# A change to a kernel

A Trainium2 kernel in raw Bass. Each change is traced through the code before it is run; then its result is given, and at the end why.

## The inputs

From the reference program:

~~~python
kernel_name = 'mk_xattn_ffn_d2_seqx_r8_a384c8'
~~~

The reference program's inputs, by name, type and shape:

~~~text
x: float32 [4, 256, 128]
ctx_1024: float32 [4, 64, 128]
L0_xattn_Wq: float32 [128, 128]
L0_xattn_bq: float32 [128]
L0_xattn_Wk: float32 [128, 128]
L0_xattn_bk: float32 [128]
L0_xattn_Wv: float32 [128, 128]
L0_xattn_bv: float32 [128]
L0_xattn_Wo: float32 [128, 128]
L0_xattn_bo: float32 [128]
L0_ffn_gate_w: float32 [8, 128]
L0_ffn_lb_bias: float32 [8]
L0_ffn_w1: float32 [8, 128, 128]
L0_ffn_w2: float32 [8, 128, 128]
L0_ffn_cfc: float32 [128, 128]
L0_ffn_cproj: float32 [128, 128]
L1_xattn_Wk1: float32 [16, 128, 8]
L1_xattn_Wv1: float32 [16, 128, 8]
L1_xattn_Wq1: float32 [16, 128, 8]
L1_xattn_Wo1: float32 [128, 128]
L1_xattn_bo1: float32 [128]
L1_xattn_Wk2: float32 [16, 128, 8]
L1_xattn_Wv2: float32 [16, 128, 8]
L1_xattn_Wq2: float32 [16, 128, 8]
L1_xattn_Wo2: float32 [128, 128]
L1_xattn_bo2: float32 [128]
L1_xattn_Wf: float32 [128, 128]
L1_xattn_bf: float32 [128]
L1_xattn_g1: float32 [128]
L1_xattn_b1: float32 [128]
L1_xattn_g2: float32 [128]
L1_xattn_b2: float32 [128]
L1_xattn_g3: float32 [128]
L1_xattn_b3: float32 [128]
L1_ffn_w_router: float32 [128, 8]
L1_ffn_w_up: float32 [7, 128, 512]
L1_ffn_w_gate: float32 [7, 128, 512]
L1_ffn_w_down: float32 [7, 512, 128]
L1_ffn_ws_up: float32 [128, 512]
L1_ffn_ws_gate: float32 [128, 512]
L1_ffn_ws_down: float32 [512, 128]
~~~

## The kernel

This version passes the check below. Parts that the changes do not touch are left out, as marked.

~~~python
from contextlib import ExitStack
import numpy as np
import concourse.bass as bass
import concourse.mybir as mybir
ALU = mybir.AluOpType
ACT = mybir.ActivationFunctionType
F32 = mybir.dt.float32
F16 = mybir.dt.float16
BF16 = mybir.dt.bfloat16
U32 = mybir.dt.uint32
I32 = mybir.dt.int32
AX_X = mybir.AxisListType.X
P = 128
B, S, SC = 4, 256, 64
H, D = 16, 8
G, T = 2, 4
GT = T * P
QUADS, SLOT = 4, 32
E0 = 9
E1, HID, CH = 8, 512, 4
NEG = -1.0e30
DV = D + 1
NPV = 3
ROWS = ["bv", "bo", "bo1", "g1", "b1", "bo2", "g2", "b2", "bf", "g3", "b3"]
CONST = {"ident": 0, "tri_q": 128, "tri_k": 256, "signs": 384, "iota": 390, "heads": 398, "experts": 414,
         "over": 422, "before": 425, "jump": 489, "home": 497, "nth": 505, "part": 508}
NCONST = 518
ROUTED, SPILL = 7, 3
TILES = ROUTED + SPILL
SLOTS = TILES * P
TILE_ORDER = [0, 1, 2, 7, 3, 4, 5, 8, 6, 9]
NOWHERE = 4096.0
PIECE = 3 * HID
WEIGHTS = {}
# ... lines 35 to 40 left out
WEIGHTS["up0"] = (1, 0)
FIRST1 = 4
PIECES = FIRST1 + E1
USED = [1280, 1152, 1280, 1408] + [PIECE] * E1
LAST = {0: 3, 1: 15, 2: 3}
GROUP_LEAD = 0.8
TABLE_LOAD = 1.3
LOAD = 5.0
ARRIVES = {"ctx": 4.5, ("split", 0): 5.5, "split": 14.0, ("ln_stats", "x0"): 8.0, "bo_add": 10.0, "kbs_zero": 7.0}
PRESSING = {'add0': 214, 'add1': -426, 'back': 211, 'bias': 30, 'bo_add': -82, 'ctx': 1, 'down0': 95, 'down1': -335, 'downr': 745, 'gate0': 403, 'gate1': 1006, 'hi1': -19, 'kblocks': 964, 'kbs_zero': -156, 'ln_norm': 183, 'ln_stats': 695, 'lo1': 990, 'masks0': -4, 'masks1': -20, 'max': 108, 'negmax': 741, 'onehot': -88, 'onehot_t': -859, 'out_norm': 111, 'plow': 1008, 'plow_pool': -341, 'pv': 253, 'rank': 1257, 'scores': 108, 'sort_low': 3, 'split': -40, 'split_low': -286, 'spots': -649, 'spread': 470, 'square': 749, 'stack': 104, 'turn': 681, 'up0': 139, 'up1': -542, 'vctx': 249, 'xsplit': -69}
SHARED = 6
HOP = 0.17
def steps():
    after = {}
    def chain(seq, *first):
        prev = list(first)
        for e in seq:
            after.setdefault(e, []).extend(prev)
            prev = [e]
        return prev[0]
    def also(e, *before):
        after[e].extend(before)
    ctx = chain([("split", 0), ("ctx",), ("bias",)])
    k0 = chain([("stack", "k0", 0, j) for j in range(QUADS)], ctx)
    masks0 = chain([("masks0",)], ctx)
    masks1 = chain([("masks1",)], masks0)
# ... lines 67 to 73 left out
    def attention(a, g, k, q):
        before, line = [k, q], []
        if a == 1:
            before += [masks1, room]
        for b in (2 * g, 2 * g + 1):
            if a == 1:
                before = [chain([("kblocks", 1, b)], *before)]
                if b >= 2:
                    also(("kblocks", 1, b), ("scores", 1, b - 2, 15))
            before = [chain([("max", a, b, u) for u in range(12 if a == 1 else 4)] + [("negmax", a, b)], *before)]
            line += [(a, b, u) for u in range(LAST[a] + 1)]
        for i, s in enumerate(line):
            chain([("scores", *s), plow(*s), ("pv", *s)])
            also(("scores", *s), ("negmax", a, s[1]), masks0)
            if i:
                for kind in ("scores", "pv"):
                    also((kind, *s), (kind, *line[i - 1]))
            if i >= 2:
                also(plow(*s), plow(*line[i - 2]))
            if s[2] == LAST[a]:
                chain([("out_norm", a, s[1])], ("pv", *s))
            if s[2] == 0:
                also(("pv", *s), ("square", "v1", g) if a == 1 else ("vctx", a))
                if s[1] % 2:
                    also(("pv", *s), ("out_norm", a, s[1] - 1))
        return chain([("turn", f"o{a}", g), ("square", f"o{a}", g)], ("out_norm", a, 2 * g + 1))
    def normed(name, g, *first):
        return chain([("ln_stats", name, g), ("ln_norm", name, g), ("turn", name, g)], *first)
    def experts0(g, turned, spread):
        for k in range(E0):
            chain([("up0", g, k, 0), ("down0", g, k, 0)])
            also(("up0", g, k, 0), turned, ("split_low", 1, 2))
            if k:
                also(("up0", g, k, 0), ("up0", g, k - 1, 0), spread)
                also(("down0", g, k, 0), ("down0", g, k - 1, 0))
        return chain([("add0", g)], ("down0", g, E0 - 1, 0))
    def experts1(g, normed, turned):
        chain([("xsplit", g)], normed)
        gate = chain([("gate1", g), ("rank", g)], turned)
        spots = chain([("onehot", g)], gate, *[("back", 0, CH + TILES - 1)] * g)
        for j in range(3):
            for kind in ("sort_high", "sort_low"):
                chain([(kind, g, j)], spots, ("xsplit", g))
        chain([("spots", g)], gate)
        for s in range(TILES):
            chain([("onehot_t", g, s)], ("spots", g), *[(kind, g, j) for kind in ("sort_high", "sort_low") for j in range(3)])
        line = [(g, k) for k in range(CH + TILES)]
        for i, s in enumerate(line):
            shared = i < CH
            chain([("up1", *s), ("hi1", *s), ("lo1", *s), ("down1" if shared else "downr", *s)])
            if i:
                for kind in ("up1", "hi1"):
                    also((kind, *s), (kind, *line[i - 1]))
                also(("lo1", *s), *[("lo1", *x) for x in line[max(i - 2, 0):i]])
            if shared:
                also(("up1", *s), turned, ("split_low", FIRST1, 2))
                if i:
                    also(("down1", *s), ("down1", *line[i - 1]))
            else:
                tile = TILE_ORDER[i - CH]
                also(("up1", *s), *[(kind, g, tile // 4) for kind in ("sort_high", "sort_low")])
                also(("up1", *s), ("split_low", FIRST1 + 1 + tile if tile < ROUTED else PIECES - 1, 2))
                if i > CH:
                    also(("downr", *s), ("downr", *line[i - 1]))
                chain([("back", *s)], ("downr", *s), ("onehot_t", g, tile))
                also(("back", *s), ("back", *line[i - 1]) if i > CH else ("add1", g, 0))
        chain([("add1", g, 0)], ("down1", g, CH - 1))
        chain([("add1", g, 1)], ("back", *line[-1]))
    for g in range(G):
        chain([("bo_add", g)])
        e = normed("x0", g)
        e = chain([("stack", "q0", g, j) for j in range(QUADS)], e, ctx)
        e = attention(0, g, k0, e)
        also(e, ("bo_add", g))
        e = normed("x1", g, e)
        e = experts0(g, e, chain([("gate0", g), ("spread", g)], e))
        e = normed("x2", g, e)
        also(("ln_norm", "x2", g), ("vctx", 2))
        also(("turn", "x2", g), ("split_low", 2, 2))
        k = chain([("stack", "k1", g, j) for j in range(QUADS)], e)
        q = chain([("stack", "q1", g, j) for j in range(QUADS)], e)
        chain([("square", "v1", g)], e)
        e = attention(1, g, k, q)
        e = normed("a", g, e)
        e = chain([("stack", "q2", g, j) for j in range(QUADS)], e, k2)
        e = attention(2, g, k2, e)
        e = normed("c", g, e)
        e = chain([("square", "f", g), ("ln_stats", "f", g), ("ln_norm", "f", g)], e)
        e = normed("x3", g, e)
        experts1(g, ("ln_norm", "x3", g), e)
    return after
def plow(a, b, u):
    return ("plow" if u % 2 == 0 else "plow_pool", a, b, u)
def spill_of(g, k):
    tile = TILE_ORDER[k - CH] if k >= CH else 0
    return (tile - ROUTED) + SPILL * g if tile >= ROUTED else None
def spill_step(n):
    return (n // SPILL, CH + TILE_ORDER.index(ROUTED + n % SPILL))
def parts(e):
    k = e[0]
    if k == "stack":
        return [("pe", .4), ("act", .4), ("dve", 1.2)] if e[1] in ("k0", "k2") else [("pe", .7), ("act", .6), ("dve", .7)]
    if k == "scores":
        return [("pe", .46), ("act", .75 if e[1] == 1 else .95)]
    if k == "max":
        return [("pe", .43 if e[1] == 1 else .22), ("dve", .6)]
    if k == "split":
        return [("dve", .8 if e[1] else 2.3)]
    if k == "ln_norm":
        return [("dve", {"a": 2.6, "c": 3.2, "f": 4.3, "x3": 1.2}.get(e[1], 2.4))]
    if k == "plow":
        return [("dve", .65 if e[1] == 1 else .75)]
    if k == "up0":
        return [("pe", .87), ("act", 1.25), ("dve", .7)] if e[2] else [("pe", .65), ("act", .6), ("dve", .7)]
    return {"up1": [("pe", 1.35), ("act", .6), ("dve", .69)],
            "down0": [("pe", 1.)], "add0": [("dve", .7)], "spread": [("dve", .4), ("pe", .4), ("act", .6)], "down1": [("pe", .67)],
            "split_low": [("pool", 1.25)], "plow_pool": [("pool", .85 if e[1:2] == (1,) else 1.15)],
            "lo1": [("pool", 1.17)], "xsplit": [("act", .6), ("pool", 1.2)], "rank": [("pe", .5), ("dve", 3.3)],
            "onehot": [("dve", 2.4)], "sort_high": [("pe", .87), ("act", .6)], "sort_low": [("pe", .87), ("dve", .7)],
            "spots": [("pe", .25), ("act", .6)], "onehot_t": [("dve", .29)],
            "downr": [("pe", .67), ("act", .29), ("dve", .3)], "back": [("pe", .47)],
            "turn": [("pe", .95), ("act", .6), ("dve", 1.4 if e[1:2] in (("x1",), ("x3",)) else .69)], "square": [("pe", .75), ("dve", 1.35)],
            "negmax": [("dve", .6), ("pe", .3), ("act", .4)], "pv": [("pe", .25)], "out_norm": [("dve", .9)],
            "hi1": [("act", .62)], "add1": [("dve", 1.1 if e[2:] == (1,) else .7)], "ln_stats": [("dve", 1.28), ("pool", 1.5)],
            "kblocks": [("dve", 1.35)], "gate0": [("pe", 1.), ("dve", 4.2)], "gate1": [("pe", 1.), ("dve", 3.3)],
            "ctx": [("pe", .9), ("act", .3), ("dve", .8)], "vctx": [("pe", .7), ("dve", 2.)], "bias": [("dve", 2.1)],
            "masks0": [("dve", .6)], "masks1": [("dve", 1.4)], "kbs_zero": [("pool", 3.6)], "bo_add": [("pool", 1.2)]}[k]
def group(e):
    if e[0] in ("kblocks", "max", "negmax", "scores", "plow", "plow_pool", "pv", "out_norm"):
        return e[2] // 2
    if e[0] in ("gate0", "gate1", "spread", "up0", "up1", "hi1", "lo1", "down0", "down1", "add0", "add1", "bo_add",
                "xsplit", "rank", "onehot", "sort_high", "sort_low", "spots", "onehot_t", "downr", "back"):
        return e[1]
    return e[2] if e[0] != "split_low" and len(e) > 2 else 0
def reader(e):
    return 1 if e[0] in ("max", "scores", "up1", "gate0", "gate1", "rank") else len(parts(e)) - 1
def banks_of(e):
    if e[0] == "up1" or e[0] == "up0" and e[2]:
        return 2
    return int(e[0] in ("max", "scores", "up0", "ctx", "vctx", "stack", "turn", "square", "negmax", "gate0", "gate1",
                        "spread", "rank", "sort_high", "sort_low", "spots", "downr"))
def schedule():
    after = steps()
    stages = {e: parts(e) for e in after}
    behind, waiting = {e: [] for e in after}, {}
    for e, before in after.items():
# ... lines 220 to 226 left out
    for (kind, _), line in lines.items():
# ... lines 228 to 241 left out
    def longest(e):
        if e not in todo:
            whole, widest = sum(d + HOP for _, d in stages[e]), max(d for _, d in stages[e])
            todo[e] = max([longest(s) + (widest if e[0] == s[0] else whole)
                           for s in behind[e]], default=0.0)
        return todo[e]
# ... lines 248 to 251 left out
    first, taken = {}, {}
# ... lines 253 to 255 left out
    def kind_of(e):
        return e[0], len(stages[e])
    def urgency(e):
        return todo[e] - GROUP_LEAD * group(e) + PRESSING.get(e[0], 0) + PRESSING.get(e[:2], 0)
    def banks(e):
        known = [b for b in range(SHARED) if b not in holder or holder[b] in end]
        return sorted(known, key=lambda b: end[holder[b]] if b in holder else 0.0)[:banks_of(e)]
    def other_table(e):
        want = {"scores": "exp", "gate0": "exp", "gate1": "exp"}.get(e[0], "silu" if e[0] == "up1" else table)
        return want if want != table else None
# ... lines 266 to 325 left out
def order0(k):
    return E0 - 1 if k == 0 else k - 1
def order(n):
    return (E1 - 1 + n) % E1
def build(nc, x, ctx, const, weights, down0, qkbias, rows, gates, places, out):
    orders, _, bank = schedule()
    engines = ("pe", "act", "dve", "pool")
    nth = {}
    for kind in sorted({e[0] for n in engines for e in orders[n]}):
# ... lines 335 to 340 left out
        scores = [e for e in orders["pe"] if e[0] == "scores" and group(e) == g]
# ... lines 342 to 349 left out
    def down_before(g, k):
        return (down_mm[1], nth[("down1", g, k)]) if k < CH else (downr_mm, nth[("downr", g, k)])
    with ExitStack() as stk:
        def sb(name, shape, dt=F32):
            return stk.enter_context(nc.sbuf_tensor(name, shape, dt))
        def sem(name):
            return stk.enter_context(nc.semaphore(name))
# ... lines 357 to 375 left out
        which = sb("which", [P, G, 4], I32)
# ... lines 377 to 382 left out
        wraw = sb("wraw", [P, 2, PIECE])
        wh = sb("wh", [P, sum(USED)], F16)
        wl = sb("wl", [P, sum(USED)], F16)
        wd0 = sb("wd0", [P, E0 * P])
        X = sb("X", [P, G, T, P])
        copies = sb("copies", [P, 6, B * SC], F16)
        stat = sb("stat", [P, T, 6])
        mv = sb("mv", [P, 7 * G, T, 2])
        rstd = sb("rstd", [P, 7 * G, T])
        lnx = sb("lnx", [P, G, T, P])
        lni = sb("lni", [P, G, T, P])
        act = sb("act", [P, G, T, P])
        o_n = lnx
        tF = sb("tF", [P, G, GT])
        tH = sb("tH", [P, G, 2, GT], F16)
        tL = sb("tL", [P, G, 2, GT], F16)
        QS = sb("QS", [P, G, QUADS, GT], F16)
        T1 = sb("T1", [P, 2, GT], F16)
        kbs = sb("kbs", [P, 2, QUADS, 4, S], F16)
        KBX = sb("KBX", [P, QUADS, B, 4, SC], F16)
        VBX = [sb("VBXh", [P, 2, B, H // 2, 2 * DV], F16), sb("VBXl", [P, 2, B, H // 2, 2 * DV], F16)]
        VS = [sb("VSh", [P, G, T, H, DV], F16), sb("VSl", [P, G, T, H, DV], F16)]
        MX = sb("MX", [P, B, 2, H])
        MP = sb("MP", [P, B, 2, P], BF16)
        MT = sb("MT", [P, B, S], BF16)
# ... lines 408 to 423 left out
        KS = [hr[:, g].rearrange("p a k -> p (a k)").bitcast(F16).rearrange("p (j k) -> p j k", j=QUADS) for g in range(G)]
# ... lines 425 to 438 left out
        onehot = route[:].rearrange("p (t s) -> p t s", t=T)
        onehot_t = route[:].rearrange("p (s k) -> p s k", s=TILES)
        hid0 = [[pr[:, g, 0, :], pr[:, g, 1, :], prh[:, g, 0:2, :].rearrange("p a k -> p (a k)").bitcast(F32)] for g in range(G)]
        ps = [stk.enter_context(nc.psum_tensor(f"ps{i}", [P, GT], F32)) for i in range(8)]
        in_ctx, in_cst, in_x, in_small = sem("in_ctx"), sem("in_cst"), sem("in_x"), sem("in_small")
        in_w, in_wd0, out_done = [sem("in_w0"), sem("in_w1")], sem("in_wd0"), sem("out_done")
        zeroed, wpad_zero, xb_ready = sem("zeroed"), sem("wpad_zero"), sem("xb_ready")
        const_ready, bias_rows, bias_ready = sem("const_ready"), sem("bias_rows"), sem("bias_ready")
        ctx_turned, ctx_high, ctx_ready = sem("ctx_turned"), sem("ctx_high"), sem("ctx_ready")
        vctx_mm, vctx_ready = sem("vctx_mm"), sem("vctx_ready")
        w_high, w_ready = sem("w_high"), sem("w_ready")
        stack_mm, stack_high, stack_ready = sem("stack_mm"), sem("stack_high"), sem("stack_ready")
        ln_stat, ln_rstd, ln_done = sem("ln_stat"), sem("ln_rstd"), sem("ln_done")
        turn_mm, turn_first, turn_ready = sem("turn_mm"), sem("turn_first"), sem("turn_ready")
        kb_ready = sem("kb_ready")
        max_mm, max_read, neg_ready = sem("max_mm"), sem("max_read"), sem("neg_ready")
        neg_mm, negT_ready = sem("neg_mm"), sem("negT_ready")
        sc_mm, pr_ready, prh_ready, pv_done = sem("sc_mm"), sem("pr_ready"), sem("prh_ready"), sem("pv_done")
        prl_ready = {"plow": sem("prl_ready"), "plow_pool": sem("prl_ready_pool")}
        o_ready = sem("o_ready")
        sq_mm, sq_read = sem("sq_mm"), sem("sq_read")
        g0_mm, g0_lg, g0_exp, g0_ready = sem("g0_mm"), sem("g0_lg"), sem("g0_exp"), sem("g0_ready")
        g1_mm, g1_lg, g1_sub, g1_exp, g1_ready = sem("g1_mm"), sem("g1_lg"), sem("g1_sub"), sem("g1_exp"), sem("g1_ready")
# ... lines 462 to 474 left out
        dve_step, act_step, pool_step = sem("dve_step"), sem("act_step"), sem("pool_step")
# ... lines 476 to 479 left out
        def consts(name, n):
            return cst[:, CONST[name]:CONST[name] + n]
        def row(name):
            i = ROWS.index(name)
            return rowb[:, i * P:(i + 1) * P]
        def rows4(name):
            return row(name).unsqueeze(1).broadcast_to([P, T, P])
        def weight(piece, col):
            o = sum(USED[:piece]) + col
            return wh[:, o:o + P], wl[:, o:o + P]
        LN = {"x0": (X, lnx, 1e-5, None), "x1": (X, lnx, 1e-5, None), "x2": (X, lni, 1e-5, None),
              "a": (act, lnx, 1e-6, ("g1", "b1")), "c": (act, lnx, 1e-6, ("g2", "b2")),
              "f": (act, act, 1e-6, ("g3", "b3")), "x3": (X, lnx, 1e-5, None)}
        TURN = {"x0": (lnx, 0), "o0": (o_n, 1), "x1": (lnx, 0), "x2": (lni, 0), "o1": (o_n, 1),
                "a": (lnx, 0), "o2": (o_n, 1), "c": (lnx, 0), "x3": (lnx, 0)}
        STACK_OF = {"q0": "x0", "q1": "x2", "k1": "x2", "q2": "a"}
        SCALE = [float(D) ** -0.5, float(S) ** -0.5, float(SC) ** -0.5]
        last_unit = {0: 3, 1: 15, 2: 3}
        def make_low(engine, e):
            g, three, width = group(e), buffer3[e[1:]], GT if e[1] != 1 else S + P
            return engine.tensor_tensor(prl[:, g, three, 0:width], pr[:, g, buffer[("scores",) + e[1:]], 0:width],
                                        prh[:, g, three, 0:width], ALU.subtract)
        def make_hidden_low(engine, e):
            g, k = e[1:]
            return engine.tensor_tensor(hlo[:, g, k % NPV, :], hh[:, g, k % 2, :], hhi[:, g, k % NPV, :], ALU.subtract)
        def expert_weights(g, k):
            if k < CH:
                return [weight(FIRST1, HID * i + k * P) for i in range(3)]
            tile, n = TILE_ORDER[k - CH], spill_of(g, k)
            if n is None:
                return [[weight(FIRST1 + 1 + tile, HID * i + c * P) for c in range(CH)] for i in range(3)]
            w = spill_w[n % 2]
            return [[[w[:, a, HID * i + c * P:HID * i + (c + 1) * P] for a in range(2)] for c in range(CH)] for i in range(3)]
        block = stk.enter_context(nc.Block())
        @block.sync
        def _(sp):
            def piece(i):
                if i >= 2:
                    sp.wait_ge(w_ready, nth_split[i - 2])
                sp.dma_start(wraw[:, i % 2, 0:USED[i]], weights[:, sum(USED[:i]):sum(USED[:i + 1])]).then_inc(in_w[i % 2], 16)
            sp.dma_start(cx, ctx.rearrange("(t p) d -> p t d", p=P)).then_inc(in_ctx, 16)
            sp.dma_start(cst[:], const).then_inc(in_cst, 16)
            piece(0)
            sp.dma_start(X[:], x.rearrange("(g t p) d -> p g t d", g=G, p=P)).then_inc(in_x, 16)
            sp.wait_ge(zeroed, 1)
            for r in range(2):
                sp.dma_start(braw[r:r + 1, :, :], qkbias).then_inc(bias_rows, 16)
            sp.dma_start(rowb[:], rows.partition_broadcast(P)).then_inc(in_small, 16)
            sp.dma_start(wg[:], gates).then_inc(in_small, 16)
            piece(1)
            sp.dma_start(wd0[:], down0).then_inc(in_wd0, 16)
            for i in range(2, PIECES):
                piece(i)
            sp.wait_ge(vctx_mm, nth[("vctx", 2)])
            sp.wait_ge(stack_mm, nth[("stack", "k2", 0, QUADS - 1)])
            sp.dma_start(slots, places.partition_broadcast(P)).then_inc(in_slots, 16)
            sp.wait_ge(w_ready, nth_split[PIECES - 1])
            first = sum(USED[:FIRST1 + 1])
            for n in range(SPILL * G):
                g, k = spill_step(n)
                if n % SPILL == 0:
                    sp.wait_ge(which_ready, nth[("rank", g)])
                if n >= 2:
                    g_, k_ = spill_step(n - 2)
                    sp.wait_ge(downr_mm, nth[("downr", g_, k_)])
                r = sp.value_load(which[0:1, g, n % SPILL:n % SPILL + 1], min_val=0, max_val=(ROUTED - 1) * PIECE)
                for a, w in enumerate((wh, wl)):
                    sp.dma_start(spill_w[n % 2][:, a, :], w[:, bass.ds(r + first, PIECE)]).then_inc(in_spill[n % 2], 16)
            for g in range(G):
                sp.wait_ge(add_read, nth[("add1", g, 1)])
                sp.dma_start(out.rearrange("(g t p) d -> p g t d", g=G, p=P)[:, g], X[:, g]).then_inc(out_done, 16)
            sp.wait_ge(out_done, 16 * G)
        @block.gpsimd
        def _(pool):
            step = [0]
            def link(ins):
                step[0] += 1
                ins.then_inc(pool_step, 1)
                pool.wait_ge(pool_step, step[0])
            nc.gpsimd.memset(braw, 0.0).then_inc(zeroed, 1)
            nc.gpsimd.memset(KBX[:].bitcast(U32), 0).then_inc(zeroed, 1)
            nc.gpsimd.memset(neghalf[:], -0.5).then_inc(zeroed, 1)
            for v in VBX:
                nc.gpsimd.memset(v[:], 0.0).then_inc(zeroed, 1)
            nc.gpsimd.memset(MP[:], 0.0).then_inc(zeroed, 1)
            nc.gpsimd.memset(wpad[:], 0.0).then_inc(wpad_zero, 1)
            pool.wait_ge(zeroed, 6)
            nc.gpsimd.memset(VBX[0][0:64, :, :, :, D:DV], 1.0).then_inc(zeroed, 1)
            pool.wait_ge(zeroed, 7)
            nc.gpsimd.memset(VBX[0][64:128, :, :, :, D + DV:2 * DV], 1.0).then_inc(zeroed, 1)
            pool.wait_ge(zeroed, 8)
            nc.gpsimd.memset(VS[0][:, :, :, :, D:DV], 1.0).then_inc(zeroed, 1)
            nc.gpsimd.memset(VS[1][:, :, :, :, D:DV], 0.0).then_inc(zeroed, 1)
            for e in orders["pool"]:
                kind, n = e[0], nth[e]
                if kind == "ln_stats":
                    k = n - 1
                    pool.wait_ge(ln_stat, n)
                    link(nc.gpsimd.tensor_scalar(rstd[:, k, :], mv[:, k, :, 1], LN[e[1]][2], None, ALU.add))
                    nc.gpsimd.tensor_tensor(rstd[:, k, :], rstd[:, k, :], neghalf[:], ALU.pow).then_inc(ln_rstd, 1)
                elif kind == "kbs_zero":
                    for i in range(2):
                        nc.gpsimd.memset(kbs[:, i].bitcast(U32), 0).then_inc(zeroed, 1)
                elif kind == "bo_add":
                    pool.wait_ge(in_x, 16)
                    pool.wait_ge(in_small, 32)
                    nc.gpsimd.tensor_tensor(act[:, e[1]], X[:, e[1]], rows4("bo"), ALU.add).then_inc(xb_ready, 1)
                elif kind == "split_low":
                    _, i, j = e
                    pool.wait_ge(w_high, nth[("split", i)])
                    first, end = j * HID, min((j + 1) * HID, USED[i])
                    cols = slice(sum(USED[:i]) + first, sum(USED[:i]) + end)
                    nc.gpsimd.tensor_tensor(wl[:, cols], wraw[:, i % 2, first:end], wh[:, cols],
                                            ALU.subtract).then_inc(w_ready, 1)
                elif kind == "lo1":
                    pool.wait_ge(hi1_ready, nth[("hi1",) + e[1:]])
                    make_hidden_low(nc.gpsimd, e).then_inc(lo1_ready, 1)
                elif kind == "xsplit":
                    g = e[1]
                    pool.wait_ge(x_high, n)
                    nc.gpsimd.tensor_tensor(xhl[g][:, 1], lnx[:, g], xhl[g][:, 0], ALU.subtract).then_inc(x_ready, 1)
                elif kind == "plow_pool":
                    pool.wait_ge(prh_ready, nth[("scores",) + e[1:]])
                    make_low(nc.gpsimd, e).then_inc(prl_ready[kind], 1)
        @block.tensor
        def _(pe):
            emptied = {}
            split_seen = [0]
            def take(b, read_signal, value):
                if b in emptied:
                    pe.wait_ge(*emptied[b])
                emptied[b] = (read_signal, value)
            def need_piece(i):
                if i + 1 > split_seen[0]:
                    pe.wait_ge(w_ready, nth_split[i])
                    split_seen[0] = i + 1
            def split_mm(o, a, b, start=True, stop=True, **kw):
                nc.tensor.matmul(o, a[0], b[0], start=start, stop=False, **kw)
                nc.tensor.matmul(o, a[0], b[1], start=False, stop=False, **kw)
                return nc.tensor.matmul(o, a[1], b[0], start=False, stop=stop, **kw)
            pe.wait_ge(in_cst, 16)
            for e in orders["pe"]:
# ... lines 622 to 636 left out
                elif kind == "stack":
# ... lines 638 to 644 left out
                    else:
                        src, width = [tH[:, g, 0, :], tL[:, g, 0, :]], GT
                        if j == 0:
                            pe.wait_ge(turn_ready, nth[("turn", STACK_OF[name], g)])
                    take(bank[e][0], stack_ready, n)
                    biased = name in ("q0", "k0")
# ... lines 651 to 655 left out
                        mm = nc.tensor.matmul(o[:, 0:width], bsl[:, 0 if name == "q0" else 1, j * P:(j + 1) * P],
                                              ones[:, 0:width], start=False, stop=True)
                    mm.then_inc(stack_mm, 1)
                elif kind == "turn":
                    _, name, g = e
                    src = TURN[name][0]
                    if name[:1] == "o":
                        pe.wait_ge(o_ready, nth[("out_norm", int(name[1]), 2 * g + 1)])
                    else:
                        pe.wait_ge(ln_done, nth[("ln_norm", name, g)])
                    take(bank[e][0], turn_ready, n)
                    for t in range(T):
                        mm = nc.tensor.transpose(o[:, t * P:(t + 1) * P], src[:, g, t, :], ident)
                    mm.then_inc(turn_mm, 1)
                elif kind == "square":
                    _, name, g = e
                    slot = 1 if name[:1] == "o" else 0
                    need_piece(WEIGHTS[name][0])
                    pe.wait_ge(turn_ready, nth[("turn", {"v1": "x2", "f": "c"}.get(name, name), g)])
                    take(bank[e][0], sq_read, n)
                    for t in range(T):
# ... lines 677 to 679 left out
                elif kind == "max":
# ... lines 681 to 684 left out
                    if a != 1:
                        if u == 0:
                            pe.wait_ge(stack_ready, nth[("stack", f"q{a}", g, QUADS - 1)])
                            pe.wait_ge(stack_ready, nth[("stack", f"k{a}", 0, QUADS - 1)])
                        qt, half = u // 2, u % 2
                        for i in range(2):
# ... lines 691 to 693 left out
                    else:
                        if u == 0:
                            pe.wait_ge(kb_ready, nth[("kblocks", 1, b)])
                            pe.wait_ge(const_ready, 5)
                            pe.wait_ge(stack_ready, nth[("stack", "q1", g, QUADS - 1)])
                        kb = kbs[:, b % 2]
                        if u < 4:
# ... lines 701 to 717 left out
                elif kind == "scores":
                    _, a, b, u = e
                    g = b // 2
                    if u == 0:
                        pe.wait_ge(negT_ready, nth[("negmax", a, b)])
                        pe.wait_ge(const_ready, 5 if a == 1 else 3)
                    take(bank[e][0], prh_ready, n)
# ... lines 725 to 746 left out
                elif kind == "pv":
# ... lines 748 to 751 left out
                    if u == 0:
                        take(bank[e][0], o_ready, nth[("out_norm", a, b)])
                        if a == 1:
                            pe.wait_ge(sq_read, nth[("square", "v1", g)])
                        else:
                            pe.wait_ge(vctx_ready, a // 2 + 1)
# ... lines 758 to 832 left out
                        pe.wait_ge(sorted_low, nth[("sort_low", g, tile // 4)])
# ... lines 834 to 887 left out
                elif kind == "downr":
                    _, g, k = e
                    pe.wait_ge(lo1_ready, nth[("lo1", g, k)])
                    take(bank[e][0], y_ready, n)
                    w = expert_weights(g, k)[2]
# ... lines 893 to 897 left out
                elif kind == "back":
                    _, g, k = e
                    s = TILE_ORDER[k - CH]
                    pe.wait_ge(y_ready, nth[("downr", g, k)])
                    pe.wait_ge(onehot_t_ready, nth[("onehot_t", g, s)])
                    if k == CH:
                        take(bank[e][0], add_read, nth[("add1", g, 1)])
# ... lines 905 to 912 left out
        def _(sc):
            step = [0]
            for e in orders["act"]:
                kind, n = e[0], nth[e]
                src = ps[bank[e][0]] if e in bank else None
                if kind == "ctx":
                    sc.wait_ge(ctx_turned, 1)
                    nc.scalar.copy(cxs[0][:], src[:, 0:B * SC]).then_inc(ctx_high, 1)
                elif kind == "stack":
                    _, name, g, j = e
                    width = B * SC if name in ("k0", "k2") else GT
                    sc.wait_ge(stack_mm, n)
                    if n > 2:
                        sc.wait_ge(stack_ready, n - 2)
                    nc.scalar.activation(T1[:, n % 2, 0:width], src[:, 0:width], ACT.Copy,
                                         scale=sign[name[0] + "b"]).then_inc(stack_high, 1)
                elif kind == "turn":
                    _, name, g = e
                    sc.wait_ge(turn_mm, n)
                    dst = tF[:, g, :] if name in ("x1", "x3") else tH[:, g, TURN[name][1], :]
                    nc.scalar.copy(dst, src[:]).then_inc(turn_first, 1)
                elif kind == "negmax":
                    sc.wait_ge(neg_mm, n)
                    nc.scalar.copy(MT[:, e[2], :], src[:, 0:S]).then_inc(negT_ready, 1)
                elif kind == "scores":
                    _, a, b, u = e
                    g = b // 2
                    sc.wait_ge(sc_mm, n)
                    if e in low_before:
                        kind_before, nth_before = low_before[e]
                        sc.wait_ge(prl_ready[kind_before], nth_before)
                    width = GT if a != 1 else S + P
                    nc.scalar.activation(pr[:, g, buffer[e], 0:width], src[:, 0:width], ACT.Exp,
                                         scale=SCALE[a]).then_inc(pr_ready, 1)
                    if e in nth_pv_before:
                        sc.wait_ge(pv_done, nth_pv_before[e])
                    nc.scalar.activation(prh[:, g, buffer3[e[1:]], 0:width], src[:, 0:width], ACT.Exp,
                                         scale=SCALE[a]).then_inc(prh_ready, 1)
                elif kind == "gate0":
                    sc.wait_ge(g0_lg, n)
                    nc.scalar.activation(ex[:], lg[:], ACT.Exp, scale=-1.0).then_inc(g0_exp, 1)
                elif kind == "gate1":
                    sc.wait_ge(g1_sub, n)
                    nc.scalar.activation(ex[:], zz[:], ACT.Exp).then_inc(g1_exp, 1)
                elif kind == "spread":
                    sc.wait_ge(spread_mm, n)
                    nc.scalar.copy(wspread[e[1]], src[0:64, :]).then_inc(spread_ready, 1)
                elif kind == "up0":
                    _, g, k, _ = e
                    sc.wait_ge(up_mm[0], n)
                    if k >= 2:
                        sc.wait_ge(hid_ready[0], nth[(kind, g, k - 2, 0)])
                    h = hr[:, g, k % 2, :]
                    if k == 0:
                        nc.scalar.activation(h, src[:], ACT.Relu).then_inc(act_ready[0], 1)
                    else:
                        step[0] += 1
                        nc.scalar.activation(h, src[:], ACT.Relu).then_inc(act_step, 1)
                        sc.wait_ge(act_step, step[0])
                        nc.scalar.activation(h, h, ACT.Square).then_inc(act_ready[0], 1)
                elif kind == "up1":
                    g, k = e[1:]
                    sc.wait_ge(up_mm[1], n)
                    if k >= 2:
                        sc.wait_ge(hid_ready[1], nth[(kind, g, k - 2)])
                    nc.scalar.activation(hr[:, g, k % 2, :], ps[bank[e][1]][:], ACT.Silu).then_inc(act_ready[1], 1)
                elif kind == "hi1":
                    g, k = e[1:]
                    sc.wait_ge(hid_ready[1], nth[("up1",) + e[1:]])
                    if k >= NPV:
                        sc.wait_ge(*down_before(g, k - NPV))
                    nc.scalar.copy(hhi[:, g, k % NPV, :], hh[:, g, k % 2, :]).then_inc(hi1_ready, 1)
                elif kind == "xsplit":
                    g = e[1]
                    sc.wait_ge(ln_done, nth[("ln_norm", "x3", g)])
                    nc.scalar.copy(xhl[g][:, 0], lnx[:, g]).then_inc(x_high, 1)
                elif kind == "sort_high":
                    j = e[2]
                    width = min(GT, SLOTS - j * GT)
                    sc.wait_ge(sorted_high_mm, n)
                    nc.scalar.copy(xs[:, 0, j * GT:j * GT + width], src[:, 0:width]).then_inc(sorted_high, 1)
                elif kind == "spots":
                    sc.wait_ge(spots_mm, n)
                    nc.scalar.copy(spotsT[e[1]], src[:]).then_inc(spots_ready, 1)
                elif kind == "downr":
                    g, k = e[1:]
                    sc.wait_ge(downr_mm, n)
                    if k - CH >= 4:
                        sc.wait_ge(back_mm, nth[("back", g, k - 4)])
                    nc.scalar.copy(yhl[g][:, (k - CH) % 4, 0, :], src[:, 0:P]).then_inc(y_high, 1)
        @block.vector
        def _(dve):
            step = [0]
            def link(ins):
                step[0] += 1
                ins.then_inc(dve_step, 1)
                dve.wait_ge(dve_step, step[0])
# ... lines 1010 to 1016 left out
            for e in orders["dve"]:
                kind, n = e[0], nth[e]
                src = ps[bank[e][0]] if e in bank else None
                if kind == "bias":
# ... lines 1021 to 1023 left out
                    nc.vector.scalar_tensor_tensor(bsl, braw, sign["ba"], hi, ALU.mult,
                                                   ALU.add).then_inc(bias_ready, 1)
                elif kind == "masks0":
                    heads = cst[:, CONST["heads"]:CONST["heads"] + H].unsqueeze(2)
# ... lines 1028 to 1032 left out
                elif kind == "split":
# ... lines 1034 to 1038 left out
                    if i == 0:
                        dve.wait_ge(w_high, 1)
                        nc.vector.tensor_tensor(lo, raw, hi, ALU.subtract).then_inc(w_ready, 1)
                elif kind == "ctx":
                    dve.wait_ge(ctx_high, 1)
                    nc.vector.tensor_tensor(cxs[1][:], src[:, 0:B * SC], cxs[0][:], ALU.subtract).then_inc(ctx_ready, 1)
                    dve.wait_ge(ctx_ready, 1)
                    for i in range(2):
                        nc.vector.tensor_copy(cxt[i][:], cxs[i][:].rearrange("p (b k) -> p b k", b=B).unsqueeze(2)
                                              .broadcast_to([P, B, 2, SC])).then_inc(ctx_ready, 1)
                elif kind == "vctx":
                    dve.wait_ge(vctx_mm, n)
                    dve.wait_ge(zeroed, 10)
                    dve.wait_ge(in_small, 32)
                    if e[1] == 0:
                        link(nc.vector.tensor_tensor(vtmp.rearrange("p (b d) -> p b d", b=B),
# ... lines 1055 to 1082 left out
                elif kind == "turn":
# ... lines 1084 to 1087 left out
                    if name in ("x1", "x3"):
                        whole = tF[:, g, :]
                        link(nc.vector.tensor_copy(tH[:, g, slot, :], whole))
                    nc.vector.tensor_tensor(tL[:, g, slot, :], whole, tH[:, g, slot, :], ALU.subtract).then_inc(turn_ready, 1)
                elif kind == "kblocks":
                    b = e[2]
                    dve.wait_ge(zeroed, 12)
                    dve.wait_ge(stack_ready, nth[("stack", "k1", b // 2, QUADS - 1)])
                    if b >= 2:
                        dve.wait_ge(sc_mm, nth[("scores", 1, b - 2, 15)])
                    for h in range(4):
                        pp = slice(SLOT * h, SLOT * (h + 1))
                        ins = nc.vector.tensor_copy(kbs[pp, b % 2, :, h, :], KS[b // 2][pp, :, (b % 2) * S:(b % 2) * S + S])
                    ins.then_inc(kb_ready, 1)
                elif kind == "ln_stats":
# ... lines 1103 to 1106 left out
                    if name == "x2":
                        dve.wait_ge(added0, nth[("add0", g)])
                    if n > 1:
                        dve.wait_ge(ln_stat, n - 1)
                    for t in range(T):
                        ins = nc.vector.bn_stats(stat[:, t, :], from_[:, g, t, :])
                    link(ins)
                    for t in range(T):
                        ins = nc.vector.bn_aggr(mv[:, n - 1, t, :], stat[:, t, :])
                    ins.then_inc(ln_stat, 1)
                elif kind == "ln_norm":
                    _, name, g = e
                    from_, dst, _, affine = LN[name]
                    k = nth[("ln_stats", name, g)] - 1
                    dve.wait_ge(ln_rstd, k + 1)
                    for t in range(T):
                        ins = nc.vector.tensor_scalar(dst[:, g, t, :], from_[:, g, t, :], mv[:, k, t, 0:1], rstd[:, k, t:t + 1],
                                                      ALU.subtract, ALU.mult)
                    if affine:
                        link(ins)
                        link(nc.vector.tensor_tensor(dst[:, g], dst[:, g], rows4(affine[0]), ALU.mult))
                        ins = nc.vector.tensor_tensor(dst[:, g], dst[:, g], rows4(affine[1]), ALU.add)
                    if name == "f":
                        link(ins)
                        ins = nc.vector.tensor_tensor(X[:, g], X[:, g], act[:, g], ALU.add)
                    ins.then_inc(ln_done, 1)
                    dve.wait_ge(ln_done, n)
                elif kind == "max":
                    _, a, b, u = e
                    dve.wait_ge(max_mm, n)
                    if a != 1:
                        o, heads = MX[:, b, u // 2, 8 * (u % 2):8 * (u % 2) + 8], 8
                    elif u < 4:
                        o, heads = MX[:, b, 0, 4 * u:4 * u + 4], 4
                    else:
                        o, heads = MX[:, b, 1, 2 * (u - 4):2 * (u - 4) + 2], 2
                    nc.vector.tensor_reduce(o, src[:].rearrange("p (h k) -> p h k", h=heads), AX_X,
                                            ALU.max).then_inc(max_read, 1)
                elif kind == "negmax":
                    _, a, b = e
                    dve.wait_ge(max_read, nth[("max", a, b, 11 if a == 1 else 3)])
                    dve.wait_ge(zeroed, 10)
                    link(nc.vector.tensor_scalar(MP[:, b, :, 0:H], MX[:, b], -1.0, None, ALU.mult))
                    nc.vector.scalar_tensor_tensor(MP[:, b, :, H:2 * H], MX[:, b], -1.0, MP[:, b, :, 0:H], ALU.mult,
                                                   ALU.subtract).then_inc(neg_ready, 1)
                elif kind == "plow":
                    dve.wait_ge(prh_ready, nth[("scores",) + e[1:]])
                    make_low(nc.vector, e).then_inc(prl_ready[kind], 1)
                elif kind == "out_norm":
                    _, a, b = e
                    g = b // 2
                    dve.wait_ge(pv_done, nth[("pv", a, b, last_unit[a])])
                    v = ps[SHARED + g][:, 0:2 * H * DV].rearrange("p (q h d) -> p q h d", q=2, d=DV)
                    if n > 1:
# ... lines 1161 to 1167 left out
                elif kind == "square":
# ... lines 1169 to 1171 left out
                    if name == "o0":
                        dve.wait_ge(xb_ready, nth[("bo_add", g)])
                        ins = nc.vector.tensor_tensor(X[:, g], y, act[:, g], ALU.add)
                    elif name == "v1":
# ... lines 1176 to 1189 left out
                elif kind == "gate0":
# ... lines 1191 to 1214 left out
                    link(nc.vector.reciprocal(r2[:], r1[:]))
                    nc.vector.tensor_tensor(wt[:, g], zz[:], r2[:].broadcast_to([P, T, 8]), ALU.mult).then_inc(g0_ready, 1)
                    dve.wait_ge(g0_ready, n)
                elif kind == "gate1":
# ... lines 1219 to 1222 left out
                    link(nc.vector.tensor_reduce(r1[:], lg[:], AX_X, ALU.max))
                    nc.vector.tensor_tensor(zz[:], lg[:], r1[:].broadcast_to([P, T, 8]), ALU.subtract).then_inc(g1_sub, 1)
                    dve.wait_ge(g1_exp, n)
                    link(nc.vector.tensor_reduce(r1[:], ex[:], AX_X, ALU.add))
# ... lines 1227 to 1249 left out
                    link(nc.vector.tensor_tensor(pairs[:], consts("before", 64).rearrange("p (a b) -> p a b", a=8),
                                                 needs[:].unsqueeze(1).broadcast_to([P, 8, 8]), ALU.mult))
# ... lines 1252 to 1339 left out
    def stack(w):
        w = w.reshape(w.shape[0], QUADS, 4, 1, D)
        w = np.concatenate([w, w, w, np.zeros_like(w)], axis=3)
        return w.reshape(w.shape[0], QUADS * P)
    def per_head(w):
        return w.transpose(1, 0, 2).reshape(P, P)
# ... lines 1346 to 1378 left out
    down0 = np.concatenate([f["L0_ffn_w2"].transpose(2, 0, 1).reshape(P, -1), f["L0_ffn_cproj"].T], axis=1)
    def down(w):
        return w.reshape(-1, CH, P, P).transpose(2, 0, 1, 3).reshape(P, -1, HID)
# ... lines 1382 to 1394 left out
def kernel(**inputs):
# ... lines 1396 to 1399 left out
    for name, a in _pack({k: np.asarray(v) for k, v in inputs.items()}).items():
        a = np.ascontiguousarray(a)
        arrays[f"in_{name}"] = a
        args.append(nc.dram_tensor(f"in_{name}", a.shape, mybir.dt.from_np(a.dtype), kind="ExternalInput").ap())
    out = nc.dram_tensor("out", (B * S, P), F32, kind="ExternalOutput").ap()
# ... lines 1405 to 1408 left out
~~~

## The check

Each version is built for the chip and then run in the instruction-level simulator with its race detector on. The run must end, and the outputs must be finite and agree with the reference within bounds. A version can fail by a data race, a semaphore race, a deadlock, NaN or inf, wrong values, a read of memory that it has not written, or a refusal by the build. The simulator fills memory that was never written with NaN and refuses most reads of bytes that still belong to an earlier tile. The race detector takes semaphore waits and drains, with what follows from them, as order. Queue order serves between TensorE's matmuls and transposes, except in the row-tile case below; on another engine it does not order a compute instruction's write after an earlier compute instruction's read, whatever the distance. It also counts as data races, when nothing orders them, two engines on one PSUM bank and 32-partition quadrant, reads included; two matmuls from different row tiles of one tiling mode into one bank and quadrant; and two Pool instructions in which different Q7 cores both read or both write the same 16 partitions, the cores being counted from each operand's start partition. A wait on an engine's compute instruction covers its earlier compute instructions. Most reads of SBUF or PSUM bytes last written under another tensor's name are refused, padding included.

## Change 1, to the kernel above

~~~diff
--- before.py
+++ after.py
@@ -47,7 +47,7 @@
 TABLE_LOAD = 1.3
 LOAD = 5.0
 ARRIVES = {"ctx": 4.5, ("split", 0): 5.5, "split": 14.0, ("ln_stats", "x0"): 8.0, "bo_add": 10.0, "kbs_zero": 7.0}
-PRESSING = {'add0': 214, 'add1': -426, 'back': 211, 'bias': 30, 'bo_add': -82, 'ctx': 1, 'down0': 95, 'down1': -335, 'downr': 745, 'gate0': 403, 'gate1': 1006, 'hi1': -19, 'kblocks': 964, 'kbs_zero': -156, 'ln_norm': 183, 'ln_stats': 695, 'lo1': 990, 'masks0': -4, 'masks1': -20, 'max': 108, 'negmax': 741, 'onehot': -88, 'onehot_t': -859, 'out_norm': 111, 'plow': 1008, 'plow_pool': -341, 'pv': 253, 'rank': 1257, 'scores': 108, 'sort_low': 3, 'split': -40, 'split_low': -286, 'spots': -649, 'spread': 470, 'square': 749, 'stack': 104, 'turn': 681, 'up0': 139, 'up1': -542, 'vctx': 249, 'xsplit': -69}
+PRESSING = {'add0': 214, 'add1': -426, 'back': 211, 'bias': 30, 'bo_add': -82, 'ctx': 1, 'down0': 95, 'down1': -335, 'downr': 745, 'gate0': 403, 'gate1': 1006, 'hi1': -19, 'kblocks': 964, 'kbs_zero': -156, 'ln_plain': 400, 'ln_norm': 183, 'ln_stats': 695, 'lo1': 990, 'masks0': -4, 'masks1': -20, 'max': 108, 'negmax': 741, 'onehot': -88, 'onehot_t': -859, 'out_norm': 111, 'plow': 1008, 'plow_pool': -341, 'pv': 253, 'rank': 1257, 'scores': 108, 'sort_low': 3, 'split': -40, 'split_low': -286, 'spots': -649, 'spread': 470, 'square': 749, 'stack': 104, 'turn': 681, 'up0': 139, 'up1': -542, 'vctx': 249, 'xsplit': -69}
 SHARED = 6
 HOP = 0.17
 def steps():
@@ -98,7 +98,7 @@
                     also(("pv", *s), ("out_norm", a, s[1] - 1))
         return chain([("turn", f"o{a}", g), ("square", f"o{a}", g)], ("out_norm", a, 2 * g + 1))
     def normed(name, g, *first):
-        return chain([("ln_stats", name, g), ("ln_norm", name, g), ("turn", name, g)], *first)
+        return chain([("ln_stats", name, g), (norm_kind(name), name, g), ("turn", name, g)], *first)
     def experts0(g, turned, spread):
         for k in range(E0):
             chain([("up0", g, k, 0), ("down0", g, k, 0)])
@@ -148,7 +148,7 @@
         e = normed("x1", g, e)
         e = experts0(g, e, chain([("gate0", g), ("spread", g)], e))
         e = normed("x2", g, e)
-        also(("ln_norm", "x2", g), ("vctx", 2))
+        also(("ln_plain", "x2", g), ("vctx", 2))
         also(("turn", "x2", g), ("split_low", 2, 2))
         k = chain([("stack", "k1", g, j) for j in range(QUADS)], e)
         q = chain([("stack", "q1", g, j) for j in range(QUADS)], e)
@@ -158,10 +158,14 @@
         e = chain([("stack", "q2", g, j) for j in range(QUADS)], e, k2)
         e = attention(2, g, k2, e)
         e = normed("c", g, e)
+        chain([("b3_add", g)], ("ln_plain", "x2", g))
         e = chain([("square", "f", g), ("ln_stats", "f", g), ("ln_norm", "f", g)], e)
+        also(("ln_norm", "f", g), ("b3_add", g))
         e = normed("x3", g, e)
-        experts1(g, ("ln_norm", "x3", g), e)
+        experts1(g, ("ln_plain", "x3", g), e)
     return after
+def norm_kind(name):
+    return "ln_plain" if name[0] == "x" else "ln_norm"
 def plow(a, b, u):
     return ("plow" if u % 2 == 0 else "plow_pool", a, b, u)
 def spill_of(g, k):
@@ -180,7 +184,9 @@
     if k == "split":
         return [("dve", .8 if e[1] else 2.3)]
     if k == "ln_norm":
-        return [("dve", {"a": 2.6, "c": 3.2, "f": 4.3, "x3": 1.2}.get(e[1], 2.4))]
+        return [("dve", 2.1)]
+    if k == "ln_plain":
+        return [("dve", .2), ("act", 1.3)]
     if k == "plow":
         return [("dve", .65 if e[1] == 1 else .75)]
     if k == "up0":
@@ -197,11 +203,11 @@
             "hi1": [("act", .62)], "add1": [("dve", 1.1 if e[2:] == (1,) else .7)], "ln_stats": [("dve", 1.28), ("pool", 1.5)],
             "kblocks": [("dve", 1.35)], "gate0": [("pe", 1.), ("dve", 4.2)], "gate1": [("pe", 1.), ("dve", 3.3)],
             "ctx": [("pe", .9), ("act", .3), ("dve", .8)], "vctx": [("pe", .7), ("dve", 2.)], "bias": [("dve", 2.1)],
-            "masks0": [("dve", .6)], "masks1": [("dve", 1.4)], "kbs_zero": [("pool", 3.6)], "bo_add": [("pool", 1.2)]}[k]
+            "masks0": [("dve", .6)], "b3_add": [("pool", 1.27)], "masks1": [("dve", 1.4)], "kbs_zero": [("pool", 3.6)], "bo_add": [("pool", 1.2)]}[k]
 def group(e):
     if e[0] in ("kblocks", "max", "negmax", "scores", "plow", "plow_pool", "pv", "out_norm"):
         return e[2] // 2
-    if e[0] in ("gate0", "gate1", "spread", "up0", "up1", "hi1", "lo1", "down0", "down1", "add0", "add1", "bo_add",
+    if e[0] in ("gate0", "gate1", "spread", "up0", "up1", "hi1", "lo1", "down0", "down1", "add0", "add1", "bo_add", "b3_add",
                 "xsplit", "rank", "onehot", "sort_high", "sort_low", "spots", "onehot_t", "downr", "back"):
         return e[1]
     return e[2] if e[0] != "split_low" and len(e) > 2 else 0
@@ -389,6 +395,7 @@
         stat = sb("stat", [P, T, 6])
         mv = sb("mv", [P, 7 * G, T, 2])
         rstd = sb("rstd", [P, 7 * G, T])
+        shift = sb("shift", [P, 7 * G, T])
         lnx = sb("lnx", [P, G, T, P])
         lni = sb("lni", [P, G, T, P])
         act = sb("act", [P, G, T, P])
@@ -449,6 +456,7 @@
         w_high, w_ready = sem("w_high"), sem("w_ready")
         stack_mm, stack_high, stack_ready = sem("stack_mm"), sem("stack_high"), sem("stack_ready")
         ln_stat, ln_rstd, ln_done = sem("ln_stat"), sem("ln_rstd"), sem("ln_done")
+        shift_ready, plain_done, b3_added = sem("shift_ready"), sem("plain_done"), sem("b3_added")
         turn_mm, turn_first, turn_ready = sem("turn_mm"), sem("turn_first"), sem("turn_ready")
         kb_ready = sem("kb_ready")
         max_mm, max_read, neg_ready = sem("max_mm"), sem("max_read"), sem("neg_ready")
@@ -580,6 +588,11 @@
                 elif kind == "kbs_zero":
                     for i in range(2):
                         nc.gpsimd.memset(kbs[:, i].bitcast(U32), 0).then_inc(zeroed, 1)
+                elif kind == "b3_add":
+                    g = e[1]
+                    pool.wait_ge(in_small, 32)
+                    pool.wait_ge(plain_done, nth[("ln_plain", "x2", g)])
+                    nc.gpsimd.tensor_tensor(X[:, g], X[:, g], rows4("b3"), ALU.add).then_inc(b3_added, 1)
                 elif kind == "bo_add":
                     pool.wait_ge(in_x, 16)
                     pool.wait_ge(in_small, 32)
@@ -662,7 +675,7 @@
                     if name[:1] == "o":
                         pe.wait_ge(o_ready, nth[("out_norm", int(name[1]), 2 * g + 1)])
                     else:
-                        pe.wait_ge(ln_done, nth[("ln_norm", name, g)])
+                        pe.wait_ge(plain_done if name[0] == "x" else ln_done, nth[(norm_kind(name), name, g)])
                     take(bank[e][0], turn_ready, n)
                     for t in range(T):
                         mm = nc.tensor.transpose(o[:, t * P:(t + 1) * P], src[:, g, t, :], ident)
@@ -982,9 +995,18 @@
                     if k >= NPV:
                         sc.wait_ge(*down_before(g, k - NPV))
                     nc.scalar.copy(hhi[:, g, k % NPV, :], hh[:, g, k % 2, :]).then_inc(hi1_ready, 1)
+                elif kind == "ln_plain":
+                    _, name, g = e
+                    from_, dst, _, _ = LN[name]
+                    k = nth[("ln_stats", name, g)] - 1
+                    sc.wait_ge(shift_ready, n)
+                    for t in range(T):
+                        ins = nc.scalar.activation(dst[:, g, t, :], from_[:, g, t, :], ACT.Identity, bias=shift[:, k, t:t + 1],
+                                                   scale=rstd[:, k, t:t + 1])
+                    ins.then_inc(plain_done, 1)
                 elif kind == "xsplit":
                     g = e[1]
-                    sc.wait_ge(ln_done, nth[("ln_norm", "x3", g)])
+                    sc.wait_ge(plain_done, nth[("ln_plain", "x3", g)])
                     nc.scalar.copy(xhl[g][:, 0], lnx[:, g]).then_inc(x_high, 1)
                 elif kind == "sort_high":
                     j = e[2]
@@ -1114,21 +1136,27 @@
                     for t in range(T):
                         ins = nc.vector.bn_aggr(mv[:, n - 1, t, :], stat[:, t, :])
                     ins.then_inc(ln_stat, 1)
+                elif kind == "ln_plain":
+                    k = nth[("ln_stats",) + e[1:]] - 1
+                    dve.wait_ge(ln_rstd, k + 1)
+                    nc.vector.scalar_tensor_tensor(shift[:, k, :], mv[:, k, :, 0], -1.0, rstd[:, k, :], ALU.mult,
+                                                   ALU.mult).then_inc(shift_ready, 1)
                 elif kind == "ln_norm":
                     _, name, g = e
                     from_, dst, _, affine = LN[name]
                     k = nth[("ln_stats", name, g)] - 1
+                    for t in range(T):
+                        ins = nc.vector.scalar_tensor_tensor(dst[:, g, t, :], from_[:, g, t, :], mv[:, k, t, 0:1], row(affine[0]),
+                                                             ALU.subtract, ALU.mult)
+                    link(ins)
                     dve.wait_ge(ln_rstd, k + 1)
-                    for t in range(T):
-                        ins = nc.vector.tensor_scalar(dst[:, g, t, :], from_[:, g, t, :], mv[:, k, t, 0:1], rstd[:, k, t:t + 1],
-                                                      ALU.subtract, ALU.mult)
-                    if affine:
-                        link(ins)
-                        link(nc.vector.tensor_tensor(dst[:, g], dst[:, g], rows4(affine[0]), ALU.mult))
-                        ins = nc.vector.tensor_tensor(dst[:, g], dst[:, g], rows4(affine[1]), ALU.add)
+                    to, added = dst, row(affine[1])
                     if name == "f":
-                        link(ins)
-                        ins = nc.vector.tensor_tensor(X[:, g], X[:, g], act[:, g], ALU.add)
+                        dve.wait_ge(b3_added, nth[("b3_add", g)])
+                        to = X
+                    for t in range(T):
+                        ins = nc.vector.scalar_tensor_tensor(to[:, g, t, :], dst[:, g, t, :], rstd[:, k, t:t + 1],
+                                                             X[:, g, t, :] if name == "f" else added, ALU.mult, ALU.add)
                     ins.then_inc(ln_done, 1)
                     dve.wait_ge(ln_done, n)
                 elif kind == "max":
~~~

### Trace

1. Hunks in order.
- `PRESSING` gains `'ln_plain': 400`, a scheduling weight.
- `normed` uses `norm_kind`: x0, x1, x2, x3 become `ln_plain`; a, c stay `ln_norm`, as does f.
- The `vctx` edge moves to `("ln_plain", "x2", g)`.
- New step `b3_add` after x2's `ln_plain`, before f's `ln_norm`; `experts1` takes x3's `ln_plain`.
- `parts` gets the new kinds; `group` gets `b3_add`.
- New `shift` [P, 14, 4] fp32; new semaphores `shift_ready`, `plain_done`, `b3_added`.
- Pool: `b3_add` adds row b3 to `X[:, g]`.
- PE `turn` and ACT `xsplit` wait on `plain_done` for x names.
- ACT: new `ln_plain`, four Identity activations per step.
- DVE: new `shift` op; `ln_norm` rewritten, its `ln_rstd` wait moved below a first pass.

2. Counts. There are seven norms per group, 14 in total. `ln_plain` has 4 per group, so `shift_ready` and `plain_done` reach 8. `ln_norm` has 3 per group, so `ln_done` reaches 6. `rstd` and `mv` are still indexed by `k = nth[("ln_stats", ...)] - 1`, 0 to 13, which fits `shift`. `shift` costs 14*4*4 = 224 bytes per partition; the whole total cannot be formed. The lines of `schedule` that keep the DVE and ACT stages of a kind in one order are left out.

3. DVE `shift`, first trip: x0 of g 0, say k = 0. `dve.wait_ge(ln_rstd, 1)` follows Pool's `pow`, which follows `link` and `pool.wait_ge(ln_stat, n)`, which follows bn_aggr. So both `mv[:, 0, :, 0]` and `rstd[:, 0, :]` are finished before the read. The result is -mean*rstd, [P, 4]. Two SBUF tensors from partition 0 are legal. This closes on the `ln_rstd` wait.

4. ACT `ln_plain`: `sc.wait_ge(shift_ready, n)`, then out = rstd*x - mean*rstd, the same value as before. Bias and scale are [P, 1] SBUF pointers, which an ACTIVATE takes. Is `X` ready for ACT? ln_stats read it on DVE before `shift`, so its writer is ordered through the chain. `rstd` is ordered through DVE's `ln_rstd` wait. Only the fourth activation increments `plain_done`; a wait on it covers the earlier three.

5. Could ACT overwrite `lnx[:, g]` while PE still transposes an older value? For x1 the older reader is turn o0; square o0 waits `turn_ready`, the resulting X feeds ln_stats x1, and `shift` follows. For x3 the older reader is turn c, which precedes square f and ln_norm f. Ordered in both cases. For x2, `ln_plain` writes `lni` once per group; an earlier use of it through an alias is guarded by the `vctx` edge, with DVE's `shift` behind vctx in the DVE queue and `shift_ready` covering earlier DVE work. The aliases themselves are in left-out lines.

6. Later writers of `X` against ACT's reads: square o0 writes `X[:, g]` after turn x0, which waited `plain_done`; add0 comes after turn x1 likewise. `b3_add` waits `plain_done` for x2 itself. Its own input X came from add0, which ln_stats x2 waited for through `added0`. `in_small` 32 covers `rowb`. No printed line reads X between x2 and f. f waits `b3_added` before its second pass. This pair is sound.

7. `ln_norm` arithmetic. For a: pass 1 gives (act - mean)*g1 into lnx, pass 2 gives that times rstd plus b1. For f: act = (act - mean)*g3, then X = act*rstd + (X + b3). Both equal the old formula. Between passes `link(ins)` makes DVE wait for pass 1, and `ln_rstd` covers rstd.

8. What orders pass 1 itself? It reads `mv[:, k, t, 0:1]` as a pointer scalar. The writer is in `ln_stats` on the same engine: `nc.vector.bn_aggr(mv[:, n - 1, t, :], stat[:, t, :])`, with `ins.then_inc(ln_stat, 1)` on the fourth and no DVE wait afterwards. The old code's `dve.wait_ge(ln_rstd, k + 1)` stood before this read and closed it via Pool. The diff places that wait after `link(ins)`, after all four pass-1 instructions.

9. Is queue order enough on VectorE? The Trainium skill's VectorE page says the pipeline drain does not make a same-engine read-after-write safe: a [P, 1] statistic used as the next op's scalar operand was read stale without a semaphore. The check grants queue order to TensorE only. So a bn_aggr write and the pass-1 read need a wait between them.

10. Can some other DVE wait fill in? The next ln_stats waits only `n - 1`, so it covers this bn_aggr if it comes between. Any intervening `link` also covers it, since its awaited instruction stands behind bn_aggr. A bare wait such as plow's `prh_ready` does not necessarily lead back to bn_aggr. So the question is whether such a step lies between at all six places (a, c, f for g 0 and 1). The `link` inside ln_stats stands before bn_aggr, and does not count. The schedule leaves room for Pool's 1.5 between the two, and other steps may fall there, but nothing in the code requires it; f and c of the later group have few companions, and a gap with only idle DVE leaves bn_aggr directly before pass 1.

11. Other reads in pass 1. `act` was written by square and bn_stats' `link` waited past it. The overwrite of `act` for f follows bn_stats, also behind that `link`. `lnx` for a and c was last read by PE in turn o1 or o2, which DVE waited past through square. Only `mv` is bare.

12. Deadlock: Pool's `b3_add` waits on ACT's plain x2, and DVE's f waits on Pool; the step edges match these waits, so schedule order carries no printed cycle.

13. Weighing. Values, operands and new semaphores hold as printed. The fault is the unordered read of `mv` by pass 1 after bn_aggr on VectorE. It is escaped only if an incidental DVE wait falls between at all six steps, which left-out scheduling decides. The forecast is a data race on `mv`.

Verdict before the run: it fails with a data race (chance of passing: 20 in 100).

### Result

The version failed with a data race.

~~~text
RaceCondition: Single-core race (core 0)
READ(mv) without proper synchronization with prior op WRITE(mv) which is DVE instruction #365, but this READ is only synchronized with DVE instructions through #364.
Prior Instruction I-6343 : DVE BNStatsAggregate wait:S[dve_step]>=58 out=[dt.float32@mv_set+48:[[112, 128], [1, 2]]] in=[dt.float32@stat_set:[[24, 128], [1, 6]]] 
Current Instruction I-6353 : DVE TensorScalarPtr out=[dt.float32@lnx_set:[[1024, 128], [1, 128]]] in=[dt.float32@act_set:[[1024, 128], [1, 128]], dt.float32@mv_set+48:[[112, 128], [1, 1]], dt.float32@rowb_set+384:[[1416, 128], [1, 128]]] op0=AluOpType.subtract reverse0=False op1=AluOpType.mult reverse1=False apply_transpose=False is_tensor_scalar_addr=False is_scalar_tensor_tensor=True is_tensor_tensor_scan=False negate_second_output=False 
~~~

## Trying a fix

Step 8 found this fault. The prior op is `bn_aggr` #365; the pass-1 read is ordered only through #364. Offset 48 in `mv` rows of 112 is k = 6, t = 0; `rowb` offset 384 is `g1`, so this is norm a of group 0. Pass 1 needs `ln_stat` at k + 1.

~~~diff
--- before.py
+++ after.py
@@ -1146,4 +1146,5 @@
                     from_, dst, _, affine = LN[name]
                     k = nth[("ln_stats", name, g)] - 1
+                    dve.wait_ge(ln_stat, k + 1)
                     for t in range(T):
                         ins = nc.vector.scalar_tensor_tensor(dst[:, g, t, :], from_[:, g, t, :], mv[:, k, t, 0:1], row(affine[0]),
~~~

The fourth `bn_aggr` raises `ln_stat` to k + 1, and this wait covers the three before it, for a, c and f in both groups. That increment stands earlier in the same queue, so no deadlock arises; a later one follows it through the `n - 1` wait. Pass 1 still precedes the `ln_rstd` wait. The risk left is a second race the first one hid, perhaps over an alias of `lni` or `X` in left-out lines. Chance of passing: 84 in 100.

The patched version passed the check.

The run confirms that the wait on `ln_stat` at k + 1 closes the reported race, and that the simulator met no second fault; the patched version was not run on a chip. The patch cures the fault with a true completion wait. It gives up nothing of the change: pass 1 still stands above `dve.wait_ge(ln_rstd, k + 1)`. Moving that wait back above pass 1 would also cure it, but would give up the overlap with Pool.

## Why change 1 failed

The rule that decides the case comes from the check: queue order serves only between TensorE instructions, so a VectorE read of what an earlier VectorE instruction wrote needs a wait or a drain that covers the writer. In the kernel before the change, `dve.wait_ge(ln_rstd, k + 1)` above the read supplied it, because Pool increments `ln_rstd` only after `pool.wait_ge(ln_stat, n)`.

The VectorE page measured stale statistics with no semaphore between consecutive ops, but says that one intervening DVE op removes that. Here at least three stand between each write and its own read, so harm on a chip is unsettled (not run).

The trace in hindsight. The deciding steps that hold are 8 and 10: the moved `ln_rstd` wait, and the search for an incidental wait. The checker's rule in step 9, that queue order is granted to TensorE only, holds too and carries the forecast alone.

Step 9 also leaned on the page's case of a statistic used as the next op's scalar operand. Bytes of one t are never read by the very next op: 3 − t aggregates and t pass-1 instructions, three in all, lie between, and the page says that one suffices.

Step 10 guessed at "f and c of the later group", resting on the left-out schedule; the pair reported is "a" of group 0. The result settles that no covering wait fell there. The patched version's pass shows that no other fault was met in the simulator.

To carry over. When a semaphore wait is moved below new VectorE work, list every operand that it ordered through another engine, same-engine results such as bn_aggr's statistics included, and find for each moved-up read a wait or a drain that still covers its writer.
